# Eight-head cross-attention followed by a quantised gated feed-forward layer

A Trainium2 kernel in raw Bass, and a series of changes to it. Each change is traced through the code, then its result is given.

Every engine runs the same loop over steps `m` from -32 to 341, and constants such as `PE_M` or `ACT_M` say at which step it does each piece of work. TensorE scores 128 attention units twice: once for the row maxima that VectorE reduces, and again with the maxima added, for ScalarE's exponentials and the weighted sums. The maxima are split into three BF16 parts, transposed in a PSUM bank and copied to `mt`, while the FFN weights are averaged, rounded and transposed in between. Semaphores alone order the engines; on TensorE, `take` makes its caller wait for the previous reader of a shared bank, `psG` or `psU`. An engine stopped at one step issues nothing of its later steps, so the step constants decide whether the waits can be met.

## The inputs

The reference program's inputs, by name, type and shape:

~~~text
x: float32 [16, 64, 256]
ctx_2048: float32 [16, 64, 256]
L0_xattn_gamma: float32 []
L0_ffn_w_gate: float32 [1024, 256]
L0_ffn_w_up: float32 [1024, 256]
L0_ffn_w_down: float32 [256, 1024]
L0_ffn_ln_weight: float32 [1024]
~~~

## The kernel

This version passes the check below. Parts that the changes do not touch are left out, as marked.

~~~python
from contextlib import ExitStack
import concourse.bass as bass
from concourse import mybir
ALU = mybir.AluOpType
ACT = mybir.ActivationFunctionType
AX = mybir.AxisListType
F32 = mybir.dt.float32
BF16 = mybir.dt.bfloat16
F16 = mybir.dt.float16
P = 128
B, D, L = 16, 64, 256
HEADS = 8
DH = D // HEADS
ROWS = B * D
T = ROWS // P
BH = P // DH
HALF = BH // 2
HID = 1024
PARTS = 3
REP = DH * PARTS
STACK = REP * PARTS
STACK_M = STACK + PARTS
A_BANKS = 3
MBUF = 4
QT, LT, KC = L // P, L // P, L // P
IC = HID // P
NBUF = 3
LAG = 14
RING = 8
GROUP = 4
SCALE = float(DH) ** -0.5
EPS = 1e-5
RMS_EPS = 1e-6
QP = 127.0
HALF_LOW = 1536.0
ROUND = 12582912.0 + 0x6600
N_W = float(HID * L)
DMA = 16
PE_CTX, PE_M, PE_OTR, PE_RET, PE_ATR = 15, 23, 66, 70, 82
PE_G0, PE_G1, PE_HTR0, PE_HTR1, PE_DOWN = 86, 88, 105, 107, 113
ACT_CTX0, ACT_CTX, ACT_M, ACT_O, ACT_AQ, ACT_AT = -18, 16, 23, 61, 79, 82
ACT_T0, ACT_T1, ACT_SQ, ACT_HQ, ACT_H0, ACT_H1 = 84, 88, 92, 101, 108, 114
DVE_DEN, DVE_NORM, DVE_X1, DVE_LN, DVE_AGGR, DVE_XN, DVE_AMAX = 66, 66, 67, 68, 70, 74, 74
DVE_GU0, DVE_H0, DVE_GU1, DVE_H1, DVE_HMAX, DVE_OUT = 88, 88, 89, 89, 96, 113
POOL_M, DVE_M, DVE_MAX, POOL_RSTD = 23, 22, (0, 1), 77
POOL_A, POOL_HW0, POOL_HW1, POOL_CR, POOL_H = 84, 97, 97, 100, 103
SP_OUT = 115
QK_AT = (-25, 34, 59, 75, 92, 108, 124)
LOAD_AT = (19, 51, 74, 100, 134, 168, 208)
DVE_STAT, POOL_XHAT, ACT_QK1, POOL_QK1, ACT_QK2, POOL_QK3, QK_STORE = -13, -3, -6, 4, 7, 14, 15
SP_W, ACT_LNW, SP_X3 = (27, 48), 42, 55
ACT_WS, PE_W, DVE_W = (12, 50, 68), (24, 51, 71), (25, 52, 71)
POOL_WQ, DVE_WQ = (43, 60, 78), (48, 57, 78)
WB_AT, WB_LAG, WB_BANK, WB_DVE = (49, 53, 59, 63, 80, 84), 0, (1, 1, 1, 1, 0, 0), (0, 0, 0, 1, 0, 1)
PE_OTR_HALF, ACT_O_HALF, DVE_HALF, LAST_FILL = 54, 47, 51, (1, 3, 4, 10, 7, 1)
G1_LATE, DVE_HW6, DVE_MAX6, B_THREE = 4, 71, 81, 12
BANK_CTX, BANK_M, BANK_OTR, BANK_RET, BANK_ATR, BANK_HTR0, BANK_DOWN = 1, 1, 0, 0, 1, 0, 0
FIRST = -BH
HEAD_WORK, A_WORK, A_FILL, MT_FILL = 14, 5, 3, 3
A_LATE = 46
A_PAIRS = (15, 18, 20, 23, 26, 28, 31, 33)
PE_M0, ACT_M0, DVE_M0 = 28, 25, 26
PE_M1, ACT_M1, DVE_M1 = 42, 43, 38
B_FILL, A_SIDE, B_SIDE = (0, 0, 0, 1, 4, 0, 0, 0), 8, 8
PV_LAG = 2
PERIOD = 2 * BH
LAST = (PERIOD * (T - 1) + SP_OUT) // 2 + 2
N = BH * T
def tile_at(m, r):
    u, rest = divmod(m - r, PERIOD)
    return u if rest == 0 and 0 <= u < T else None
def ffn_at(m, r, c):
    u = tile_at(m, r)
    if c == 0:
        return u
    return T - 2 if tile_at(m, r + G1_LATE) == T - 2 else None if u == T - 2 else u
def split_at(m, r):
    return QK_AT.index(m - r) + 1 if m - r in QK_AT else None
def half_at(m, r):
    k, rest = divmod(m - r, PERIOD // 2)
    return k if rest == 0 and 0 <= k < 2 * T else None
def unit(n):
    t, i = divmod(n, BH)
    return t, i, HALF * (i // HALF) + 2 * (i % GROUP) + (i % HALF) // GROUP
def a_slot(n):
    return A_PAIRS[n // 2] + n % 2 if n < BH else max(A_LATE + n - BH, 2 * n)
A_AT = {a_slot(n): n for n in range(N)}
assert list(A_AT) == sorted(A_AT) and len(A_AT) == N
def a_unit(n):
    return unit(n)[2] if n >= BH else HALF * (n // HALF) + n % HALF // 2 + GROUP * (n % 2)
def before(n, home):
    return 1 + max([-1] + [k for k in range(n) if home(k) is home(n)])
def b_unit(s):
    return s if s >= BH else s // GROUP * GROUP + (0, 2, 1, 3)[s % GROUP]
def build(nc, x, ctx_in, gamma, w_gate, w_up, w_down, ln_weight, out):
    q_scratch = nc.dram_tensor("q_scratch", (T, DH, PARTS, BH, L), BF16, kind="Internal").ap()
    k_scratch = nc.dram_tensor("k_scratch", (T, PARTS, DH, BH, L), BF16, kind="Internal").ap()
# ... lines 98 to 100 left out
    with ExitStack() as ctx:
        def sb(name, shape, dt=F32):
            return ctx.enter_context(nc.sbuf_tensor(name, shape, dt))
        def ps(name):
            return ctx.enter_context(nc.psum_tensor(name, [P, 512], F32))
        def sem(name):
            return ctx.enter_context(nc.semaphore(name))
# ... lines 108 to 137 left out
        rden = sb("rden", [P, 2, QT, HALF])
        on = sb("on", [P, QT, 2, HALF, DH])
        x1 = sb("x1", [P, 2, L])
        stats2 = sb("stats2", [P, 6])
        mv2 = sb("mv2", [P, 2])
        rstd2 = sb("rstd2", [P, 1])
        xn = sb("xn", [P, L])
        aq = sb("aq", [P, L])
        aT = sb("aT", [P, KC, P], BF16)
        a_max = sb("a_max", [P, 1])
        a_inv = sb("a_inv", [P, 1])
        a_sig = sb("a_sig", [P, 1])
        wsum = sb("wsum", [P, 3])
        wmean = sb("wmean", [P, 3])
        winv = sb("winv", [P, 3])
        whalf = sb("whalf", [P, 1])
        tscale = sb("tscale", [P, 1])
        hscale = sb("hscale", [P, 1])
        hscale2 = sb("hscale2", [P, 1])
        hscale127 = sb("hscale127", [P, 1])
        th = sb("th", [P, 2, 512])
        k_strips = th[:, :, :].rearrange("p c (j l) -> p (c j) l", l=L)
        gu = sb("gu", [P, 2, 512])
        h = sb("h", [P, HID])
        unused = sb("unused", [P, HID * L // P])
# ... lines 163 to 252 left out
        s_st = [sem("out_stored0"), sem("out_stored1")]
        s_ws = sem("w_abs_sums")
        s_wt = sem("w_totals")
        s_wm = sem("w_means")
        s_wr = sem("w_rounded")
        s_wq = sem("w_limited")
        s_wtr = sem("w_transposed")
        s_wT = sem("wT_act")
        s_wTd = sem("wT_dve")
        s_dve = sem("dve_chain")
        s_pool = sem("pool_chain")
        block = ctx.enter_context(nc.Block())
        def low(rows):
            return rows.bitcast(F16)[:, 0::2]
        def half_bank(bank):
            return bank[:, :].bitcast(F16)
        def gate_up(u, c):
            return ((psA[0], psA[1]), (psA[2], psB[1]))[c] if u == T - 1 else (psG, psU)
        def b_bank(s):
            if s < BH:
                return (psB[0], psB[1], psG)[s % 3]
            return (psB[0], psB[1], psA[2])[s % 3] if s >= N - B_THREE else psB[s % 2]
        def otr_bank(u):
            return psA[1] if u == T - 1 else banks[BANK_OTR]
        def ret_bank(u):
            return psA[2] if u == T - 1 else banks[BANK_RET]
        def atr_bank(u):
            return psO if u == T - 1 else banks[BANK_ATR]
        def htr_bank(u, c):
            return (psA[0], psO)[c] if u == T - 1 else banks[BANK_HTR0]
        def down_bank(u):
            return psA[1] if u == T - 1 else banks[BANK_DOWN]
        def sum_bank(t, half):
            return psA[0] if (t, half) == (T - 1, 1) else psO
        def w_rows(k):
            w, r = divmod(k, 2)
            src = half_bank(banks[WB_BANK[k]])
            if w < 2:
                return wgT[:, w, :, 512 * r:512 * (r + 1)], src.rearrange("p (a b) -> p a b", a=KC)
            return wdT[:, 4 * r:4 * r + 4, :].rearrange("p a b -> p (a b)"), src
        WB = {m: k for k, m in enumerate(WB_AT)}
        def store(eng, t, k, c):
            src, dst = ((k_parts, k_scratch[t, c]), (q_parts, q_scratch[t, :, c]))[k]
            eng.dma_start(dst.rearrange("d b l -> b d l"), src[:, t, c, :]).then_inc(s_parts[t - 1], DMA)
        def first_rest(eng, t, k):
            eng.wait_ge(s_p1, 2 * t + k - 1)
            eng.tensor_tensor(rest[:, t % 2, k, :], (c_sb[:, t, :], xhat[:, t % 4, :])[k],
                              (k_parts, q_parts)[k][:, t, 0, :], ALU.subtract).then_inc(s_r1, 1)
        def split_max(eng, k, link):
            eng.wait_ge(s_red, HALF * (k + 1))
            if k >= 2:
                eng.wait_ge(s_mt, k - 1)
            worst, part = mneg[:, k % MBUF, :], m_parts[:, k % 2]
            link(eng.tensor_copy(part[:, 0, :], worst))
            link(eng.tensor_tensor(mrest[:, k % 2, :], worst, part[:, 0, :], ALU.subtract))
            link(eng.tensor_copy(part[:, 1, :], mrest[:, k % 2, :]))
            eng.tensor_tensor(part[:, 2, :], mrest[:, k % 2, :], part[:, 1, :], ALU.subtract).then_inc(s_ms, 1)
        def third_part(eng, t, k):
            eng.wait_ge(s_p2, 2 * t + k - 1)
            part = (k_parts, q_parts)[k]
            eng.tensor_tensor(part[:, t, 2, :], rest[:, t % 2, k, :], part[:, t, 1, :], ALU.subtract).then_inc(s_p3, 1)
        def weighted(u):
            return w_sb[:, 0, 0:HID] if u == T - 1 else hw
        def weigh(eng, u, c):
            eng.wait_ge(s_h, 2 * u + c + 1)
            if 0 < u < T - 1:
                eng.wait_ge(s_hq, u)
            elif u == 0:
                eng.wait_ge(s_lnw, 2 * DMA)
            half = slice(c * 512, (c + 1) * 512)
            eng.tensor_tensor(weighted(u)[:, half], h[:, half], lnw[:, half], ALU.mult).then_inc(s_hw, 1)
        def load_k(eng, t, a, units):
            rows = k_scratch[t, :, :, units].rearrange("c d b l -> (c d) (b l)")
            eng.dma_start(k_stack[a:STACK:PARTS, t % NBUF, units].rearrange("p b l -> p (b l)"),
                          rows).then_inc(s_stack[t % NBUF], DMA)
        def load_q(eng, t, c, units):
            rows = q_scratch[t, :, :, units].rearrange("d a b l -> (d a) (b l)")
            eng.dma_start(q_stack[REP * c:REP * (c + 1), t % NBUF, units].rearrange("p b l -> p (b l)"),
                          rows).then_inc(s_stack[t % NBUF], DMA)
        def x_group(t):
            return t if t < 2 else 2 + t // 4
        def load_x(eng, g):
            eng.dma_start(c_sb[:, g, :], ctx_rows[g].rearrange("g p l -> p g l")).then_inc(s_c[x_group(g.start)], DMA)
            eng.dma_start(x_sb[:, g, :], x_rows[g].rearrange("g p l -> p g l")).then_inc(s_x[x_group(g.start)], DMA)
        def load_w(eng, k):
            w = (w_gate, w_up, w_down)[k]
            eng.dma_start(w_sb[:, k, :].rearrange("p (c n) -> p c n", c=w.shape[0] // P),
                          w.rearrange("(c p) n -> p c n", p=P)).then_inc(s_w[k], DMA)
        def max_at(m, r, early):
            k = half_at(m, r)
            return early.index(m) if m in early else k if k and k >= 2 else None
        def load_ones(eng):
            eng.wait_ge(s_rows, 1)
            eng.dma_start(k_stack[STACK:STACK_M].rearrange("p g b l -> p (g b) l"),
                          one_rows[:, :].unsqueeze(1).to_broadcast([PARTS, NBUF * BH, L])).then_inc(s_ones, DMA)
        @block.sync
        def _(sp):
            for t in range(2):
                sp.dma_start(c_sb[:, t, :], ctx_rows[t]).then_inc(s_c[t], DMA)
                sp.dma_start(x_sb[:, t, :], x_rows[t]).then_inc(s_x[t], DMA)
            load_w(sp, 0)
            load_x(sp, slice(2, 4))
            for m in range(2 * FIRST, 2 * LAST):
                if m == SP_X3:
                    load_x(sp, slice(4, T))
                t = split_at(m, QK_STORE)
                if t is not None:
                    for c in range(PARTS):
                        for k in range(1 if t == 1 else 0, 2):
                            sp.wait_ge((s_p1, s_p2, s_p3)[c], 2 * t + k - 1)
                            store(sp, t, k, c)
                if m in LOAD_AT:
                    t = LOAD_AT.index(m) + 1
                    units = slice(0, BH)
                    if t > NBUF:
                        sp.wait_ge(s_b, BH * (t - NBUF + 1))
                    sp.wait_ge(s_parts[t - 1], 2 * PARTS * DMA)
                    for c in range(PARTS):
                        load_k(sp, t, c, units)
                    if t > 1:
                        for c in range(PARTS):
                            load_q(sp, t, c, units)
                if m in SP_W:
                    load_w(sp, SP_W.index(m) + 1)
                k = half_at(m, ACT_M)
                if k and k >= 2:
                    t, half = divmod(k, 2)
                    sp.wait_ge(s_mtsb, k + 1)
                    sp.dma_start(q_stack[STACK:STACK_M, t % NBUF, half * HALF:(half + 1) * HALF, :]
                                 .rearrange("c b (q l) -> c (b q) l", q=QT), mt[0:PARTS * HALF * QT, k % 2, :]).then_inc(s_mrow[half], DMA)
                u = tile_at(m, SP_OUT)
                if u is not None:
                    sp.wait_ge(s_out, u + 1)
                    sp.dma_start(out_rows[u], y_sb[:, u % 2, :]).then_inc(s_st[u % 2], DMA)
            for i in range(2):
                sp.wait_ge(s_st[i], DMA * (T // 2))
        @block.tensor
        def _(pe):
            read = {}
            def take(bank, reader, count):
                if bank in read:
                    pe.wait_ge(*read[bank])
                elif banks[bank] is psG:
                    pe.wait_ge(s_exp, BH)
                read[bank] = (reader, count)
            def keep_clock(count):
                for _ in range(count):
                    pe.matmul(psB[0][:, :], aT[:, 0, :], wgT[:, 0, 0, 0:512], start=True, stop=True)
            a_banks = psA + [psO]
            def a_home(n):
                return a_banks[n % (A_BANKS + 1)] if n < BH else psA[n % A_BANKS]
            def b_home(s):
                return b_bank(s)
            def a_free(n):
                if before(n, a_home):
                    pe.wait_ge(s_red, before(n, a_home))
            def b_free(s):
                if before(s, b_home):
                    pe.wait_ge(s_exp, before(s, b_home))
                if b_home(s) is psA[2]:
                    pe.wait_ge(s_red, N)
            def idle_work(count):
                for _ in range(count):
                    pe.matmul(psB[0][:, 0:KC * P], aT[:, 0, :], aT[:, :, :].rearrange("p a b -> p (a b)"), start=True, stop=True)
            def side_work(bank, strip_row):
                rows = slice(32 * strip_row, 32 * strip_row + 32)
                pe.matmul(bank[:, :], aT[rows, 0, :], aT[rows].rearrange("p a b -> p (a b)").unsqueeze(1)
                          .to_broadcast([32, 2, KC * P]), start=True, stop=True)
            def strips(bh):
                rows = slice(32 * (bh // GROUP), 32 * (bh // GROUP) + 32)
                return xhat[rows, 0, :], k_strips[rows, bh % GROUP, :]
            def turn_h(u):
                pe.wait_ge(s_hq, u + 1)
                take(BANK_HTR0, s_hT, u + 1)
                for ic in range(IC):
                    mm = pe.transpose(half_bank(banks[BANK_HTR0])[:, ic * P:(ic + 1) * P],
                                      low(hq[:, ic * P:(ic + 1) * P]), ident_h[:, :])
                mm.then_inc(s_htr, 1)
            def down(u):
                if u < T - 1:
                    take(BANK_DOWN, s_out, u + 1)
                if u == 0:
                    pe.wait_ge(s_wT, WB_DVE.count(0))
                    pe.wait_ge(s_wTd, WB_DVE.count(1))
                for ic in range(IC):
                    if ic == 0 and u == T - 1:
# ... lines 439 to 441 left out
                    mm = pe.matmul(down_bank(u)[:, 0:L], hT[:, ic, :], wdT[:, ic, :], start=(ic == 0), stop=(ic == IC - 1))
                mm.then_inc(s_y, 1)
            pe.wait_ge(s_aT0, 1)
            idle_work(HEAD_WORK)
            pe.wait_ge(s_ident, 3)
            for m in range(2 * FIRST, 2 * LAST):
                n, after = divmod(m, 2)
                k = A_AT.get(m)
                if k is not None and k < BH and k % 2 == 0:
                    if k == 0:
                        idle_work(A_WORK)
                        pe.wait_ge(s_xhat0, 1)
                    if k < 2 * GROUP:
                        pe.wait_ge(s_km, k // 2 + 1)
                    a_free(k)
                    a_free(k + 1)
                    for qt in range(QT):
                        for j in range(2):
                            q, kk = strips(a_unit(k + j))
                            mm = pe.matmul(a_home(k + j)[:, qt * L:(qt + 1) * L], q[:, qt * P:(qt + 1) * P], kk,
                                           start=True, stop=True)
                            if qt == QT - 1:
                                mm.then_inc(s_a, 1)
                        if k < A_SIDE:
                            for j in range(2):
                                side_work(psB[j], 2 + j)
                    if m < PE_M0:
                        idle_work(A_FILL)
                if k is not None and k >= BH:
                    t, i, bh = unit(k)
                    if i == 0:
                        pe.wait_ge(s_stack[t % NBUF], 2 * PARTS * DMA * ((t + NBUF - 1) // NBUF))
                    a_free(k)
                    for qt in range(QT):
                        mm = pe.matmul(a_home(k)[:, qt * L:(qt + 1) * L],
                                       q_stack[0:STACK, t % NBUF, bh, qt * P:(qt + 1) * P],
                                       k_stack[0:STACK, t % NBUF, bh, :], start=True, stop=True)
                    mm.then_inc(s_a, 1)
                b = n - LAG
                if after and 0 <= b < BH and b % 2 == 0:
                    b_free(b)
                    for _ in range(B_FILL[b // 2]):
                        pe.matmul(b_home(b)[:, 0:KC * P], aT[:, 0, :], aT[:, :, :].rearrange("p a b -> p (a b)"), start=True, stop=True)
                    b_free(b + 1)
                    for lt in range(LT):
                        for j in range(2):
                            q, kk = strips(unit(b_unit(b + j))[2])
                            pe.matmul(b_home(b + j)[:, lt * L:(lt + 1) * L], kk[:, lt * P:(lt + 1) * P], q,
                                      start=(lt == 0), stop=False)
                        if 0 < b < B_SIDE:
                            side_work(psU, 2)
                    if b % HALF == 0:
                        pe.wait_ge(s_mtsb, b // HALF + 1)
                    for j in range(2):
                        bank = b_home(b + j)[:, :].rearrange("p (a q l) -> p q a l", a=LT, q=QT)
                        for qt in range(QT):
                            i = QT * (unit(b_unit(b + j))[2] % HALF) + qt
                            mm = pe.matmul(bank[:, qt], pick[:, i:i + 1].to_broadcast([STACK, P]),
                                           mt[:, b // HALF, :].unsqueeze(1).to_broadcast([STACK, LT, P]), start=False, stop=(qt == QT - 1))
                        mm.then_inc(s_b, 1)
                if after and BH <= b < N:
                    t, i, bh = unit(b)
                    if b == BH:
                        pe.wait_ge(s_ones, DMA)
                    if i % HALF == 0:
                        pe.wait_ge(s_mrow[i // HALF], DMA * t)
                    b_free(b)
                    for lt in range(LT):
                        mm = pe.matmul(b_home(b)[:, lt * L:(lt + 1) * L],
                                       k_stack[:, t % NBUF, bh, lt * P:(lt + 1) * P],
                                       q_stack[:, t % NBUF, bh, :], start=True, stop=True)
                    mm.then_inc(s_b, 1)
                g = (n - LAG - PV_LAG) // GROUP
                if after and (n - LAG - PV_LAG) % GROUP == GROUP - 1 and 0 <= g < N // GROUP:
# ... lines 516 to 518 left out
                    if i == 0:
                        pe.wait_ge(s_vt, 2 * (t + 1))
                        if t == 0:
                            pe.wait_ge(s_red, BH)
                        if t:
                            pe.wait_ge(s_oev, t)
                    if sum_bank(t, half) is psA[0]:
                        pe.wait_ge(s_red, N)
                    for lt in range(LT):
                        for j in range(GROUP):
                            mm = pe.matmul(sum_bank(t, half)[32 * j:32 * (j + 1), half * L:(half + 1) * L],
                                           vt[:, t % 2, lt, half * GROUP + j, par, :],
                                           probs[:, (GROUP * g + j) % RING, lt * L:(lt + 1) * L],
                                           start=(par == 0 and lt == 0), stop=(par == 1 and lt == LT - 1))
                    mm.then_inc(s_pv, 1)
                t = tile_at(m, PE_CTX)
                if t is not None:
                    take(BANK_CTX, s_vt, 2 * (t + 1))
                    pe.wait_ge(s_c[x_group(t)], DMA)
                    for lt in range(LT):
                        mm = pe.transpose(banks[BANK_CTX][:, lt * P:(lt + 1) * P], c_sb[:, t, lt * P:(lt + 1) * P], ident[:, :])
                    mm.then_inc(s_ctr, 1)
                k = max_at(m, PE_M, (PE_M0, PE_M1))
                if k is not None:
                    take(BANK_M, s_mtsb, k + 1)
                    pe.wait_ge(s_ms, k + 1)
                    pe.transpose(banks[BANK_M][0:PARTS * HALF * QT, 0:P // 2].bitcast(BF16),
                                 m_parts[:, k % 2].rearrange("p c n -> p (c n)"), ident_b[:, :]).then_inc(s_mt, 1)
                    if k == 0:
                        idle_work(MT_FILL)
                if m in PE_W:
                    w = PE_W.index(m)
                    take(1, s_wm, w + 1)
                    pe.wait_ge(s_ws, w + 1)
                    pe.matmul(psU[:, 0:1], ones[:, :], wsum[:, w:w + 1], start=True, stop=True).then_inc(s_wt, 1)
                if m in WB:
                    k = WB[m]
                    bank = half_bank(banks[WB_BANK[k]])
                    take(WB_BANK[k], (s_wT, s_wTd)[WB_DVE[k]], WB_DVE[:k + 1].count(WB_DVE[k]))
                    w, r = divmod(k, 2)
                    pe.wait_ge(s_wq, w + 1)
                    for j in range(8):
                        if w < 2:
                            kc, row = divmod(j, 4)
                            at = (4 * r + row) * L + kc * P
                        else:
                            ic, hc = 4 * r + j // 2, j % 2
                            at = hc * HID + ic * P
                        mm = pe.transpose(bank[:, j * P:(j + 1) * P], low(w_sb[:, w, at:at + P]), ident_h[:, :])
                    mm.then_inc(s_wtr, 1)
                if tile_at(m, PE_OTR_HALF) == T - 1:
                    pe.wait_ge(s_red, N)
                    pe.wait_ge(s_oev, T)
                    for k in range(2):
                        mm = pe.transpose(otr_bank(T - 1)[:, k * P:(k + 1) * P], o_sb[:, k * P:(k + 1) * P], ident[:, :])
                    mm.then_inc(s_otr, 1)
                u = tile_at(m, PE_OTR)
                if u is not None:
# ... lines 577 to 583 left out
                    for k in range(0 if u < T - 1 else 2, 4):
                        mm = pe.transpose(otr_bank(u)[:, k * P:(k + 1) * P], o_sb[:, k * P:(k + 1) * P], ident[:, :])
                    mm.then_inc(s_otr, 1)
                u = tile_at(m, PE_RET)
                if u is not None:
# ... lines 589 to 593 left out
                    for qt in range(QT):
                        mm = pe.transpose(ret_bank(u)[:, qt * P:(qt + 1) * P],
                                          on[:, qt].rearrange("p a b d -> p (a b d)"), ident[:, :])
                    mm.then_inc(s_ret, 1)
                u = tile_at(m, PE_ATR)
                if u is not None:
# ... lines 600 to 604 left out
                    for kc in range(KC):
                        mm = pe.transpose(half_bank(atr_bank(u))[:, kc * P:(kc + 1) * P], low(aq[:, kc * P:(kc + 1) * P]), ident_h[:, :])
                    mm.then_inc(s_atr, 1)
                for c, r in ((0, PE_G0), (1, PE_G1)):
                    u = ffn_at(m, r, c)
                    if u is not None:
                        if c == 0:
                            pe.wait_ge(s_aT, u + 1)
                            pe.wait_ge(s_wT, WB_DVE[:4].count(0))
                            pe.wait_ge(s_wTd, WB_DVE[:4].count(1))
                        if (u, c) == (T - 1, 1):
                            pe.wait_ge(s_exp, N)
                        for w, bank, done, reader in ((0, gate_up(u, c)[0], s_g, s_gu), (1, gate_up(u, c)[1], s_u, s_h)):
                            if u < T - 1:
                                take(w, reader, 2 * u + c + 1)
                            for kc in range(KC):
                                mm = pe.matmul(bank[:, :], aT[:, kc, :], wgT[:, w, kc, c * 512:(c + 1) * 512],
                                               start=(kc == 0), stop=(kc == KC - 1))
                            mm.then_inc(done, 1)
                        if (u, c) == (T - 1, 1):
                            keep_clock(LAST_FILL[2])
# ... lines 626 to 632 left out
                for c, r in ((0, PE_HTR0), (1, PE_HTR1)):
                    if tile_at(m, r) == T - 1:
                        pe.wait_ge((s_hq_last, s_hq)[c], (1, T)[c])
                        for j in range(4):
                            ic = 4 * c + j
                            mm = pe.transpose(half_bank(htr_bank(T - 1, c))[:, j * P:(j + 1) * P],
                                              low(hq[:, ic * P:(ic + 1) * P]), ident_h[:, :])
                        mm.then_inc(s_htr, 1)
                u = tile_at(m, PE_DOWN)
                if u is not None and u != T - 2:
                    down(u)
        @block.scalar
        def _(act):
            def square(u):
                if u:
                    act.wait_ge(s_cr, u)
                if u < T - 1:
                    act.wait_ge(s_h, 2 * u + 2)
                    act.activation(unused[:, 0:HID], h[:, :], ACT.Square, accum_out=ssq[:, 0:1]).then_inc(s_ssq, 1)
                else:
                    for c in range(2):
                        act.wait_ge(s_h, 2 * u + c + 1)
                        act.activation(unused[:, c * 512:(c + 1) * 512], h[:, c * 512:(c + 1) * 512], ACT.Square,
                                       accum_out=ssq[:, c:c + 1]).then_inc(s_ssq, 1)
            def round_h(u):
                act.wait_ge(s_hsig, u + 1)
                if u:
                    act.wait_ge(s_htr, u)
                first = 0 if u < T - 1 else HID // 2
                act.activation(hq[:, first:HID], weighted(u)[:, first:HID], ACT.Identity, bias=ROUND,
                               scale=h_sig[:, 0:1]).then_inc(s_hq, 1)
            def copy_h(u):
                act.wait_ge(s_htr, u + 1)
                if u:
                    act.wait_ge(s_y, u)
                act.activation(hT[:, :, :].rearrange("p a b -> p (a b)"), half_bank(banks[BANK_HTR0]),
                               ACT.Identity, bias=-HALF_LOW).then_inc(s_hT, 1)
            load_ones(act)
            for m in range(2 * FIRST, 2 * LAST):
                n, after = divmod(m, 2)
                b = n - LAG
                if after and 0 <= b < N:
# ... lines 675 to 677 left out
                    bank = b_bank(b)
                    act.activation(probs[:, b_unit(b) % RING, :], bank[:, :], ACT.Exp, scale=SCALE).then_inc(s_exp, 1)
                t = split_at(m, ACT_QK1)
                if t is not None:
                    act.wait_ge(s_c[x_group(t)], DMA)
                    act.activation(k_parts[:, t, 0, :], c_sb[:, t, :], ACT.Copy).then_inc(s_p1, 1)
                    act.wait_ge(s_xhat, t)
# ... lines 685 to 691 left out
                if t == 1:
                    for c in range(PARTS):
                        act.wait_ge((s_p1, s_p2, s_p3)[c], 2 * t - 1)
                        store(act, t, 0, c)
                if m == LOAD_AT[0]:
                    act.wait_ge(s_parts[0], 2 * PARTS * DMA)
                    for c in range(PARTS):
                        load_q(act, 1, c, slice(0, BH))
                if m == ACT_LNW:
                    act.dma_start(lnw[:, :], ln_weight.partition_broadcast(P)).then_inc(s_lnw, DMA)
                    act.dma_start(gam[:, :], gamma.partition_broadcast(P)).then_inc(s_lnw, DMA)
                if m in ACT_WS:
                    k = ACT_WS.index(m)
                    act.wait_ge(s_w[k], DMA)
                    act.activation(unused[:, :], w_sb[:, k, :], ACT.Abs,
                                   accum_out=wsum[:, k:k + 1]).then_inc(s_ws, 1)
                    act.wait_ge(s_ws, k + 1)
                k = max_at(m, ACT_M, (ACT_M0, ACT_M1))
                if k is not None:
                    act.wait_ge(s_mt, k + 1)
                    if k == 0:
                        act.wait_ge(s_pick, 2)
                    elif k == 2 or k == 3:
                        act.wait_ge(s_b, HALF * (k - 1))
                    elif k >= 4:
                        act.wait_ge(s_mrow[k % 2], DMA * (k // 2 - 1))
                    act.activation(mt[0:PARTS * HALF * QT, k % 2, :], banks[BANK_M][0:PARTS * HALF * QT, 0:P // 2].bitcast(BF16),
                                   ACT.Copy).then_inc(s_mtsb, 1)
                if tile_at(m, ACT_O_HALF) == T - 1:
# ... lines 721 to 772 left out
                if tile_at(m, ACT_H1) == T - 1:
                    act.wait_ge(s_htr, T + 1)
                    act.wait_ge(s_y, T - 1)
                    act.activation(hT[:, IC // 2:IC, :].rearrange("p a b -> p (a b)"),
                                   half_bank(htr_bank(T - 1, 1))[:, 0:HID // 2], ACT.Identity, bias=-HALF_LOW).then_inc(s_hT, 1)
                t = 0 if m == ACT_CTX0 else tile_at(m, ACT_CTX) or None
                if t is not None:
# ... lines 780 to 790 left out
            def link(ins):
                links[0] += 1
                ins.then_inc(s_dve, 1)
                dve.wait_ge(s_dve, links[0])
            def sums(u):
                return otr_bank(u)[:, :].rearrange("p (a q b d) -> p a q b d", a=2, q=QT, d=2 * DH)
            def normalise(u, a):
                dve.tensor_tensor(on[:, :, a], sums(u)[:, a, :, :, 0:DH],
                                  rden[:, a].unsqueeze(3).to_broadcast([P, QT, HALF, DH]), ALU.mult).then_inc(s_on, 1)
            def max_h(u):
                dve.wait_ge(s_hw, 2 * u + 2)
                if u:
                    dve.wait_ge(s_hsig, u)
                dve.tensor_reduce(h_max[:, :], weighted(u)[:, :], AX.X, ALU.max, apply_absolute_value=True).then_inc(s_hmax, 1)
            def scale_h(u):
                dve.wait_ge(s_hmax, u + 1)
                dve.wait_ge(s_cr, u + 1)
                link(dve.tensor_scalar(h_inv[:, :], h_max[:, :], cr127[:, 0:1], EPS / QP, ALU.mult, ALU.max))
                link(dve.reciprocal(h_rec[:, :], h_inv[:, :]))
                dve.wait_ge(s_hq, u)
                dve.wait_ge(s_out, u - 1)
                dve.tensor_tensor(h_sig[:, :], h_rec[:, :], cr[:, :], ALU.mult).then_inc(s_hsig, 1)
                dve.tensor_tensor(yscale[:, u % 2:u % 2 + 1], h_inv[:, :], wmean[:, 2:3], ALU.mult).then_inc(s_ysc, 1)
            def out_tile(u):
                dve.wait_ge(s_y, u + 1)
                dve.wait_ge(s_ysc, u + 1)
                if u >= 2:
                    dve.wait_ge(s_st[u % 2], DMA * (u // 2))
                dve.scalar_tensor_tensor(out=y_sb[:, u % 2, :], in0=down_bank(u)[:, 0:L], scalar=yscale[:, u % 2:u % 2 + 1],
                                         in1=x1[:, u % 2, :], op0=ALU.mult, op1=ALU.add).then_inc(s_out, 1)
# ... lines 821 to 989 left out
        def _(pool):
            links = [0]
            def link(ins):
                links[0] += 1
                ins.then_inc(s_pool, 1)
                pool.wait_ge(s_pool, links[0])
# ... lines 996 to 1003 left out
            pool.memset(one_rows[:, :], 1.0).then_inc(s_rows, 1)
            pool.memset(ones[:, :], 1.0).then_inc(s_const, 1)
            pool.wait_ge(s_vt0, 1)
            for i in range(2):
                for b in range(2):
                    pool.memset(vt[:, b, :, :, i, 2 * DH * i + DH:2 * DH * i + DH + 1], 1.0).then_inc(s_vt0, 1)
            def k_of_strip(j):
                pool.tensor_scalar(k_strips[:, j, :], c_sb[:, 0, :], strip[:, j:j + 1], 0.0, ALU.mult, ALU.add).then_inc(s_km, 1)
            def inverse(t):
                pool.wait_ge(s_xvar, t + 1)
                link(pool.tensor_scalar(rstd[:, t:t + 1], mv[:, t, 1:2], 1.0, EPS, ALU.mult, ALU.add))
                pool.tensor_tensor(rstd[:, t:t + 1], rstd[:, t:t + 1], neg_half[:, t:t + 1], ALU.pow).then_inc(s_rstd, 1)
            pool.wait_ge(s_const, 3)
            pool.wait_ge(s_strip, 1)
            pool.wait_ge(s_c[0], DMA)
            k_of_strip(0)
            inverse(0)
# ... lines 1021 to 1023 left out
            for m in range(2 * FIRST, 2 * LAST):
# ... lines 1025 to 1040 left out
                    for k in range(2):
                        third_part(pool, t, k)
                t = split_at(m, POOL_QK1)
                if t is not None:
                    pool.wait_ge(s_xhat, t)
                    for k in range(2):
                        if t >= 3:
                            pool.wait_ge(s_p3, 2 * t + k - 5)
                        first_rest(pool, t, k)
                if m in POOL_WQ:
                    k = POOL_WQ.index(m)
                    pool.wait_ge(s_wm, k + 1)
                    pool.tensor_scalar(w_sb[:, k, :], w_sb[:, k, :], winv[:, k:k + 1], ROUND, ALU.mult,
                                       ALU.add).then_inc(s_wr, 1)
                k = half_at(m, POOL_M)
                if k and k not in DVE_MAX:
                    split_max(pool, k, link)
                u = tile_at(m, POOL_RSTD)
                if u is not None:
                    pool.wait_ge(s_var2, u + 1)
                    link(pool.tensor_scalar(rstd2[:, :], mv2[:, 1:2], 1.0, EPS, ALU.mult, ALU.add))
                    pool.tensor_tensor(rstd2[:, :], rstd2[:, :], neg_half[:, 0:1], ALU.pow).then_inc(s_rstd2, 1)
                u = tile_at(m, POOL_A)
                if u is not None:
                    if u < T - 1:
# ... lines 1066 to 1108 left out
_INS = ["x", "ctx_2048", "L0_xattn_gamma", "L0_ffn_w_gate", "L0_ffn_w_up", "L0_ffn_w_down", "L0_ffn_ln_weight"]
def kernel(**inputs):
# ... lines 1111 to 1116 left out
    for name in _INS:
        a = _np.ascontiguousarray(inputs[name])
        arrays[f"in_{name}_dram"] = a
        args.append(nc.dram_tensor(f"in_{name}_dram", a.shape, _mybir.dt.from_np(a.dtype), kind="ExternalInput").ap())
    args.append(nc.dram_tensor("out_0_dram", (B, D, L), F32, kind="ExternalOutput").ap())
# ... lines 1122 to 1125 left out
~~~

## The check

Each version is built for the chip and then run in the instruction-level simulator with its race detector on. The run must end, and the outputs must be finite and agree with the reference within bounds. A version can fail by a data race (a PSUM bank conflict among them), a semaphore race, a deadlock, NaN or inf, wrong values, a read of memory that it has not written, or a refusal by the build. The simulator fills memory that was never written with NaN and refuses most reads of bytes that still belong to an earlier tile.

## Change 1, to the kernel above

This one passes the check and is taken as given; a later change starts from it.

~~~diff
--- before.py
+++ after.py
@@ -49,8 +49,8 @@
 LOAD_AT = (19, 51, 74, 100, 134, 168, 208)
 DVE_STAT, POOL_XHAT, ACT_QK1, POOL_QK1, ACT_QK2, POOL_QK3, QK_STORE = -13, -3, -6, 4, 7, 14, 15
 SP_W, ACT_LNW, SP_X3 = (27, 48), 42, 55
-ACT_WS, PE_W, DVE_W = (12, 50, 68), (24, 51, 71), (25, 52, 71)
-POOL_WQ, DVE_WQ = (43, 60, 78), (48, 57, 78)
+ACT_WS, PE_W, DVE_W = (12, 52, 68), (24, 53, 71), (25, 53, 71)
+POOL_WQ, DVE_WQ = (43, 60, 78), (48, 55, 78)
 WB_AT, WB_LAG, WB_BANK, WB_DVE = (49, 53, 59, 63, 80, 84), 0, (1, 1, 1, 1, 0, 0), (0, 0, 0, 1, 0, 1)
 PE_OTR_HALF, ACT_O_HALF, DVE_HALF, LAST_FILL = 54, 47, 51, (1, 3, 4, 10, 7, 1)
 G1_LATE, DVE_HW6, DVE_MAX6, B_THREE = 4, 71, 81, 12
@@ -60,7 +60,7 @@
 A_LATE = 46
 A_PAIRS = (15, 18, 20, 23, 26, 28, 31, 33)
 PE_M0, ACT_M0, DVE_M0 = 28, 25, 26
-PE_M1, ACT_M1, DVE_M1 = 42, 43, 38
+PE_M1, ACT_M1, DVE_M1 = 43, 44, 38
 B_FILL, A_SIDE, B_SIDE = (0, 0, 0, 1, 4, 0, 0, 0), 8, 8
 PV_LAG = 2
 PERIOD = 2 * BH
~~~

## Change 2, to the kernel above

This one passes the check and is taken as given; some later changes start from it.

~~~diff
--- before.py
+++ after.py
@@ -36,32 +36,32 @@
 ROUND = 12582912.0 + 0x6600
 N_W = float(HID * L)
 DMA = 16
-PE_CTX, PE_M, PE_OTR, PE_RET, PE_ATR = 15, 23, 66, 70, 82
+PE_CTX, PE_M, PE_OTR, PE_RET, PE_ATR = 11, 21, 66, 70, 82
 PE_G0, PE_G1, PE_HTR0, PE_HTR1, PE_DOWN = 86, 88, 105, 107, 113
-ACT_CTX0, ACT_CTX, ACT_M, ACT_O, ACT_AQ, ACT_AT = -18, 16, 23, 61, 79, 82
+ACT_CTX0, ACT_CTX, ACT_M, ACT_O, ACT_AQ, ACT_AT = -30, 13, 20, 61, 79, 82
 ACT_T0, ACT_T1, ACT_SQ, ACT_HQ, ACT_H0, ACT_H1 = 84, 88, 92, 101, 108, 114
 DVE_DEN, DVE_NORM, DVE_X1, DVE_LN, DVE_AGGR, DVE_XN, DVE_AMAX = 66, 66, 67, 68, 70, 74, 74
 DVE_GU0, DVE_H0, DVE_GU1, DVE_H1, DVE_HMAX, DVE_OUT = 88, 88, 89, 89, 96, 113
 POOL_M, DVE_M, DVE_MAX, POOL_RSTD = 23, 22, (0, 1), 77
 POOL_A, POOL_HW0, POOL_HW1, POOL_CR, POOL_H = 84, 97, 97, 100, 103
-SP_OUT = 115
-QK_AT = (-25, 34, 59, 75, 92, 108, 124)
-LOAD_AT = (19, 51, 74, 100, 134, 168, 208)
-DVE_STAT, POOL_XHAT, ACT_QK1, POOL_QK1, ACT_QK2, POOL_QK3, QK_STORE = -13, -3, -6, 4, 7, 14, 15
-SP_W, ACT_LNW, SP_X3 = (27, 48), 42, 55
-ACT_WS, PE_W, DVE_W = (12, 50, 68), (24, 51, 71), (25, 52, 71)
-POOL_WQ, DVE_WQ = (43, 60, 78), (48, 57, 78)
-WB_AT, WB_LAG, WB_BANK, WB_DVE = (49, 53, 59, 63, 80, 84), 0, (1, 1, 1, 1, 0, 0), (0, 0, 0, 1, 0, 1)
-PE_OTR_HALF, ACT_O_HALF, DVE_HALF, LAST_FILL = 54, 47, 51, (1, 3, 4, 10, 7, 1)
+SP_OUT = 118
+QK_AT = (-25, 34, 57, 75, 92, 108, 124)
+LOAD_AT = (19, 52, 70, 89, 135, 153, 197)
+DVE_STAT, POOL_XHAT, ACT_QK1, POOL_QK1, ACT_QK2, POOL_QK3, QK_STORE = -14, -4, -6, 3, 7, 15, 12
+SP_W, ACT_LNW, SP_X3 = (35, 47), 42, 54
+ACT_WS, PE_W, DVE_W = (3, 4, 48, 52, 65, 69), (29, 54, 72), (33, 54, 72)
+POOL_WQ, DVE_WQ = (39, 69, 78), (48, 57, 77)
+WB_AT, WB_LAG, WB_BANK, WB_DVE = (49, 56, 59, 64, 80, 84), 0, (1, 1, 1, 1, 0, 0), (0, 0, 1, 0, 0, 1)
+PE_OTR_HALF, ACT_O_HALF, DVE_HALF, LAST_FILL = 54, 47, 51, (0, 2, 6, 20, 7, 3)
 G1_LATE, DVE_HW6, DVE_MAX6, B_THREE = 4, 71, 81, 12
 BANK_CTX, BANK_M, BANK_OTR, BANK_RET, BANK_ATR, BANK_HTR0, BANK_DOWN = 1, 1, 0, 0, 1, 0, 0
 FIRST = -BH
-HEAD_WORK, A_WORK, A_FILL, MT_FILL = 14, 5, 3, 3
-A_LATE = 46
+HEAD_WORK, A_WORK, A_FILL, MT_FILL = 14, 5, 3, 0
+A_LATE = 44
 A_PAIRS = (15, 18, 20, 23, 26, 28, 31, 33)
-PE_M0, ACT_M0, DVE_M0 = 28, 25, 26
-PE_M1, ACT_M1, DVE_M1 = 42, 43, 38
-B_FILL, A_SIDE, B_SIDE = (0, 0, 0, 1, 4, 0, 0, 0), 8, 8
+PE_M0, ACT_M0, DVE_M0 = 28, 4, 26
+PE_M1, ACT_M1, DVE_M1 = 38, 37, 37
+B_FILL, A_SIDE, B_SIDE = (0, 0, 0, 0, 0, 0, 0, 0), 0, (0, 0)
 PV_LAG = 2
 PERIOD = 2 * BH
 LAST = (PERIOD * (T - 1) + SP_OUT) // 2 + 2
@@ -147,7 +147,7 @@
         a_max = sb("a_max", [P, 1])
         a_inv = sb("a_inv", [P, 1])
         a_sig = sb("a_sig", [P, 1])
-        wsum = sb("wsum", [P, 3])
+        wsum = sb("wsum", [P, 6])
         wmean = sb("wmean", [P, 3])
         winv = sb("winv", [P, 3])
         whalf = sb("whalf", [P, 1])
@@ -416,8 +416,8 @@
                     pe.matmul(psB[0][:, 0:KC * P], aT[:, 0, :], aT[:, :, :].rearrange("p a b -> p (a b)"), start=True, stop=True)
             def side_work(bank, strip_row):
                 rows = slice(32 * strip_row, 32 * strip_row + 32)
-                pe.matmul(bank[:, :], aT[rows, 0, :], aT[rows].rearrange("p a b -> p (a b)").unsqueeze(1)
-                          .to_broadcast([32, 2, KC * P]), start=True, stop=True)
+                zero = aT[rows].rearrange("p a b -> p (a b)").bitcast(F32)
+                pe.matmul(bank[:, 0:2 * P], zero, zero.unsqueeze(1).to_broadcast([32, 2, P]), start=True, stop=True)
             def strips(bh):
                 rows = slice(32 * (bh // GROUP), 32 * (bh // GROUP) + 32)
                 return xhat[rows, 0, :], k_strips[rows, bh % GROUP, :]
@@ -488,7 +488,7 @@
                             q, kk = strips(unit(b_unit(b + j))[2])
                             pe.matmul(b_home(b + j)[:, lt * L:(lt + 1) * L], kk[:, lt * P:(lt + 1) * P], q,
                                       start=(lt == 0), stop=False)
-                        if 0 < b < B_SIDE:
+                        if B_SIDE[0] <= b < B_SIDE[1]:
                             side_work(psU, 2)
                     if b % HALF == 0:
                         pe.wait_ge(s_mtsb, b // HALF + 1)
@@ -549,8 +549,10 @@
                 if m in PE_W:
                     w = PE_W.index(m)
                     take(1, s_wm, w + 1)
-                    pe.wait_ge(s_ws, w + 1)
-                    pe.matmul(psU[:, 0:1], ones[:, :], wsum[:, w:w + 1], start=True, stop=True).then_inc(s_wt, 1)
+                    pe.wait_ge(s_ws, 2 * w + 2)
+                    for i in range(2):
+                        mm = pe.matmul(psU[:, 0:1], ones[:, :], wsum[:, 2 * w + i:2 * w + i + 1], start=(i == 0), stop=(i == 1))
+                    mm.then_inc(s_wt, 1)
                 if m in WB:
                     k = WB[m]
                     bank = half_bank(banks[WB_BANK[k]])
@@ -701,11 +703,13 @@
                     act.dma_start(lnw[:, :], ln_weight.partition_broadcast(P)).then_inc(s_lnw, DMA)
                     act.dma_start(gam[:, :], gamma.partition_broadcast(P)).then_inc(s_lnw, DMA)
                 if m in ACT_WS:
-                    k = ACT_WS.index(m)
+                    i = ACT_WS.index(m)
+                    k, part = divmod(i, 2)
+                    piece = slice(part * HID, (part + 1) * HID)
                     act.wait_ge(s_w[k], DMA)
-                    act.activation(unused[:, :], w_sb[:, k, :], ACT.Abs,
-                                   accum_out=wsum[:, k:k + 1]).then_inc(s_ws, 1)
-                    act.wait_ge(s_ws, k + 1)
+                    act.activation(unused[:, piece], w_sb[:, k, piece], ACT.Abs,
+                                   accum_out=wsum[:, i:i + 1]).then_inc(s_ws, 1)
+                    act.wait_ge(s_ws, i + 1)
                 k = max_at(m, ACT_M, (ACT_M0, ACT_M1))
                 if k is not None:
                     act.wait_ge(s_mt, k + 1)
@@ -1050,6 +1054,8 @@
                 if m in POOL_WQ:
                     k = POOL_WQ.index(m)
                     pool.wait_ge(s_wm, k + 1)
+                    if k == 0:
+                        pool.wait_ge(s_ms, 2)
                     pool.tensor_scalar(w_sb[:, k, :], w_sb[:, k, :], winv[:, k:k + 1], ROUND, ALU.mult,
                                        ALU.add).then_inc(s_wr, 1)
                 k = half_at(m, POOL_M)
~~~

## Change 3, on top of change 1

~~~diff
--- before.py
+++ after.py
@@ -36,9 +36,9 @@
 ROUND = 12582912.0 + 0x6600
 N_W = float(HID * L)
 DMA = 16
-PE_CTX, PE_M, PE_OTR, PE_RET, PE_ATR = 15, 23, 66, 70, 82
+PE_CTX, PE_M, PE_OTR, PE_RET, PE_ATR = 11, 21, 66, 70, 82
 PE_G0, PE_G1, PE_HTR0, PE_HTR1, PE_DOWN = 86, 88, 105, 107, 113
-ACT_CTX0, ACT_CTX, ACT_M, ACT_O, ACT_AQ, ACT_AT = -18, 16, 23, 61, 79, 82
+ACT_CTX0, ACT_CTX, ACT_M, ACT_O, ACT_AQ, ACT_AT = -18, 14, 20, 61, 79, 82
 ACT_T0, ACT_T1, ACT_SQ, ACT_HQ, ACT_H0, ACT_H1 = 84, 88, 92, 101, 108, 114
 DVE_DEN, DVE_NORM, DVE_X1, DVE_LN, DVE_AGGR, DVE_XN, DVE_AMAX = 66, 66, 67, 68, 70, 74, 74
 DVE_GU0, DVE_H0, DVE_GU1, DVE_H1, DVE_HMAX, DVE_OUT = 88, 88, 89, 89, 96, 113
@@ -60,8 +60,8 @@
 A_LATE = 46
 A_PAIRS = (15, 18, 20, 23, 26, 28, 31, 33)
 PE_M0, ACT_M0, DVE_M0 = 28, 25, 26
-PE_M1, ACT_M1, DVE_M1 = 43, 44, 38
-B_FILL, A_SIDE, B_SIDE = (0, 0, 0, 1, 4, 0, 0, 0), 8, 8
+PE_M1, ACT_M1, DVE_M1 = 41, 42, 38
+B_FILL = (0, 0, 0, 1, 4, 0, 0, 0)
 PV_LAG = 2
 PERIOD = 2 * BH
 LAST = (PERIOD * (T - 1) + SP_OUT) // 2 + 2
@@ -262,6 +262,7 @@
         s_dve = sem("dve_chain")
         s_pool = sem("pool_chain")
         block = ctx.enter_context(nc.Block())
+        HALF_ROWS = {0: slice(P // 2, P), 1: slice(0, P // 2)}
         def low(rows):
             return rows.bitcast(F16)[:, 0::2]
         def half_bank(bank):
@@ -414,10 +415,10 @@
             def idle_work(count):
                 for _ in range(count):
                     pe.matmul(psB[0][:, 0:KC * P], aT[:, 0, :], aT[:, :, :].rearrange("p a b -> p (a b)"), start=True, stop=True)
-            def side_work(bank, strip_row):
-                rows = slice(32 * strip_row, 32 * strip_row + 32)
+            def side_work(bank, bh):
+                rows = HALF_ROWS[bh // HALF]
                 pe.matmul(bank[:, :], aT[rows, 0, :], aT[rows].rearrange("p a b -> p (a b)").unsqueeze(1)
-                          .to_broadcast([32, 2, KC * P]), start=True, stop=True)
+                          .to_broadcast([P // 2, 2, KC * P]), start=True, stop=True)
             def strips(bh):
                 rows = slice(32 * (bh // GROUP), 32 * (bh // GROUP) + 32)
                 return xhat[rows, 0, :], k_strips[rows, bh % GROUP, :]
@@ -462,9 +463,8 @@
                                            start=True, stop=True)
                             if qt == QT - 1:
                                 mm.then_inc(s_a, 1)
-                        if k < A_SIDE:
-                            for j in range(2):
-                                side_work(psB[j], 2 + j)
+                        if m < PE_M0:
+                            side_work(psB[0], a_unit(k))
                     if m < PE_M0:
                         idle_work(A_FILL)
                 if k is not None and k >= BH:
@@ -488,8 +488,8 @@
                             q, kk = strips(unit(b_unit(b + j))[2])
                             pe.matmul(b_home(b + j)[:, lt * L:(lt + 1) * L], kk[:, lt * P:(lt + 1) * P], q,
                                       start=(lt == 0), stop=False)
-                        if 0 < b < B_SIDE:
-                            side_work(psU, 2)
+                        if 0 < b and m < PE_M1:
+                            side_work(psU, unit(b_unit(b))[2])
                     if b % HALF == 0:
                         pe.wait_ge(s_mtsb, b // HALF + 1)
                     for j in range(2):
~~~

The change moves the context and maximum transposes and their copies earlier, and gives `side_work` 64 rows opposite the strips in use. Two things are to be checked: whether `side_work` uses rows apart from the live `strips` and writes `psB[0]` and `psU` only while they hold nothing live, and whether VectorE can raise `s_red` to 24 without first needing the `s_wt` that TensorE signals after waiting on `s_ms`.

`HALF_ROWS` gives rows 64 to 127 for units 0 to 7 and rows 0 to 63 for the others, always the half that `strips` does not read. `psB[0]` receives no score before step 29. The `psU` calls fall at steps 33 and 37, after the `s_mtsb` wait of step 29 and before `PE_M1` = 41, so nothing live is lost.

In step 53 the wait for `s_ms` 3 stands above `PE_W`, which raises `s_wt` to 2, and `s_ms` 3 needs `s_red` 24, whose unit 23 has slot 53. A VectorE that takes its total at `DVE_W` = 53 before reducing unit 23 closes a circle there. Step 26 comes first.

At step 23 pair 6 has `a_unit(6)` = 3, so its side matmul writes all of `psB[0]` from rows 64 to 127. At step 26 pair 8 has `a_unit(8)` = 8 and writes the same bank from rows 0 to 63. The newest score that the waits between them cover is unit 5, through `s_red` 6 in `a_free(9)`, issued at step 20. The Trainium skill's page "PSUM — Partial Sum Buffer" requires software to keep different row tiles off one bank at once. No semaphore wait orders these two writes.

Verdict: it fails with a data race.

Result: the version failed with a data race.

~~~text
PsumBankConflict: PSUM bank conflict (core 0): PE WRITE(psB0) and the earlier PE WRITE(psB0) both use PSUM bank 3, partitions 0-31, and nothing orders them: the earlier instruction is PE instruction #54 and engine PE is only synchronized with PE instructions through #44. PSUM collision: two Tensor Engine matmuls from different row tiles (stationary operands at SBUF partitions 64 and 0, tiling mode 64x128) write the same PSUM bank quadrant (partitions 0-127 and 0-127) without ordering. The PE array runs different row tiles of one tiling mode concurrently; on trn2 this is NRT error 1004 (PSUM_COLLISION) at 4 or more fp32 columns per matmul and silently wrong sums at 1-2 columns. Order the two with a semaphore wait, or put them on different banks. (neuron-cc's scheduler fences such pairs, in a pass concourse does not run; Tile serializes the accesses to each PSUM bank.)
[cut]
~~~

## Change 4, on top of change 2

~~~diff
--- before.py
+++ after.py
@@ -350,8 +350,8 @@
             for t in range(2):
                 sp.dma_start(c_sb[:, t, :], ctx_rows[t]).then_inc(s_c[t], DMA)
                 sp.dma_start(x_sb[:, t, :], x_rows[t]).then_inc(s_x[t], DMA)
+            load_x(sp, slice(2, 4))
             load_w(sp, 0)
-            load_x(sp, slice(2, 4))
             for m in range(2 * FIRST, 2 * LAST):
                 if m == SP_X3:
                     load_x(sp, slice(4, T))
@@ -373,6 +373,8 @@
                         for c in range(PARTS):
                             load_q(sp, t, c, units)
                 if m in SP_W:
+                    if m == SP_W[0]:
+                        sp.wait_ge(s_stack[1], 2 * PARTS * DMA)
                     load_w(sp, SP_W.index(m) + 1)
                 k = half_at(m, ACT_M)
                 if k and k >= 2:
@@ -410,7 +412,7 @@
                 if before(s, b_home):
                     pe.wait_ge(s_exp, before(s, b_home))
                 if b_home(s) is psA[2]:
-                    pe.wait_ge(s_red, N)
+                    pe.wait_ge(s_red, HALF if s < BH else N)
             def idle_work(count):
                 for _ in range(count):
                     pe.matmul(psB[0][:, 0:KC * P], aT[:, 0, :], aT[:, :, :].rearrange("p a b -> p (a b)"), start=True, stop=True)
@@ -457,7 +459,7 @@
                     a_free(k + 1)
                     for qt in range(QT):
                         for j in range(2):
-                            q, kk = strips(a_unit(k + j))
+                            q, kk = strips(unit(k + j)[2])
                             mm = pe.matmul(a_home(k + j)[:, qt * L:(qt + 1) * L], q[:, qt * P:(qt + 1) * P], kk,
                                            start=True, stop=True)
                             if qt == QT - 1:
~~~

The change reorders early loads, makes SP wait on `s_stack[1]` before the second weight, splits the `psA[2]` wait in `b_free`, and picks first-tile score strips by `unit` instead of `a_unit`. Two things are to be checked: whether each `s_km` wait covers every `k_strips` slot its pair reads, and whether each maximum lands in the `mneg` column of the unit TensorE scored.

`k_of_strip(j)` writes `k_strips[:, j, :]` and adds one to `s_km`; Pool calls `k_of_strip(0)` first. For `k < 2 * GROUP` TensorE waits for `k // 2 + 1`, so the pair at step 15 waits for 1. `strips` picks slot `bh % GROUP`. In the version it starts from, `a_unit` gave units 0 and 4, both slot 0. Now `unit(0)[2]` is 0 but `unit(1)[2]` is 2, so the matmul for `j` = 1 reads slot 2, on rows 0 to 31, into `psA[1]`. The count 1 is met by slot 0 alone, and `s_xhat0` is the wait for `xhat`. TensorE thus reads slot 2 of `th` with no wait on Pool's write of it.

`pick` later selects row `QT * (unit(b_unit(b + j))[2] % HALF) + qt`, so maxima have to be stored by head. VectorE's reduction is in lines left out, and `a_unit` itself is unaltered. A column chosen by `a_unit(1)` = 4 would receive the maxima of unit 2, a second fault. The read of slot 2 is met first, because it produces the very scores that such a maximum would be reduced from.

Verdict: it fails with a data race.

Result: the version failed with a data race.

~~~text
RaceCondition: Single-core race (core 0)
READ(th) without proper synchronization with prior op WRITE(th) which is Pool instruction #22, but this READ is only synchronized with Pool instructions through #20.
Prior Instruction I-3494 :  PL TensorScalarPtr out=[dt.float32@th_set+512:[[1024, 128], [1, 256]]] in=[dt.float32@c_sb_set:[[2048, 128], [1, 256]], dt.float32@strip_set+2:[[4, 128], [1, 1]], 0] op0=AluOpType.mult reverse0=False op1=AluOpType.add reverse1=False apply_transpose=False is_tensor_scalar_addr=False is_scalar_tensor_tensor=False is_tensor_tensor_scan=False negate_second_output=False  update:S[k_of_strip_made]++1
[cut]
~~~

## Change 5, on top of change 2

~~~diff
--- before.py
+++ after.py
@@ -350,8 +350,8 @@
             for t in range(2):
                 sp.dma_start(c_sb[:, t, :], ctx_rows[t]).then_inc(s_c[t], DMA)
                 sp.dma_start(x_sb[:, t, :], x_rows[t]).then_inc(s_x[t], DMA)
+            load_x(sp, slice(2, 4))
             load_w(sp, 0)
-            load_x(sp, slice(2, 4))
             for m in range(2 * FIRST, 2 * LAST):
                 if m == SP_X3:
                     load_x(sp, slice(4, T))
@@ -373,6 +373,8 @@
                         for c in range(PARTS):
                             load_q(sp, t, c, units)
                 if m in SP_W:
+                    if m == SP_W[0]:
+                        sp.wait_ge(s_stack[1], 2 * PARTS * DMA)
                     load_w(sp, SP_W.index(m) + 1)
                 k = half_at(m, ACT_M)
                 if k and k >= 2:
@@ -416,8 +418,8 @@
                     pe.matmul(psB[0][:, 0:KC * P], aT[:, 0, :], aT[:, :, :].rearrange("p a b -> p (a b)"), start=True, stop=True)
             def side_work(bank, strip_row):
                 rows = slice(32 * strip_row, 32 * strip_row + 32)
-                zero = aT[rows].rearrange("p a b -> p (a b)").bitcast(F32)
-                pe.matmul(bank[:, 0:2 * P], zero, zero.unsqueeze(1).to_broadcast([32, 2, P]), start=True, stop=True)
+                pe.matmul(bank[:, :], aT[rows, 0, :], aT[rows].rearrange("p a b -> p (a b)").unsqueeze(1)
+                          .to_broadcast([32, 2, KC * P]), start=True, stop=True)
             def strips(bh):
                 rows = slice(32 * (bh // GROUP), 32 * (bh // GROUP) + 32)
                 return xhat[rows, 0, :], k_strips[rows, bh % GROUP, :]
~~~

The change loads tiles 2 and 3 before the first weight, makes SP wait on `s_stack[1]` before the second weight, and returns `side_work` to BF16 operands over a full bank. Two things are to be checked: whether `s_stack[1]` reaches its full count without work that SP issues after the wait, and whether any `side_work` call that `A_SIDE` and `B_SIDE` admit writes a bank without live data.

SP waits at step 35 for `s_stack[1]` 96. For tile 1 SP issues three `load_k` transfers at step 19, worth 48, and ScalarE issues three `load_q` transfers at its own step 19, worth 48; tile 4, the next user of that semaphore, loads at 89. Both sides first need `s_parts[0]` 96: three Q stores by SP at step -13 and three K stores by ScalarE. On its way to step 19 ScalarE needs `s_w[0]` at steps 3 and 4, whose load SP issues ahead of its loop, and `s_mt` 1 at step 4. TensorE raises that at step 28, having waited on `s_c[0]`, `s_xhat0`, `s_km`, `s_red`, `s_vt` and `s_ms`. What SP issues after the wait is the second and third weights, `SP_X3` at 54, later tiles, maxima rows and outputs. None of it feeds those steps. The reordered loads use separate semaphores, `s_c[2]`, `s_x[2]` and `s_w[0]`.

`A_SIDE` is 0, and `if k < A_SIDE` is false for every `k` from 0 up. `B_SIDE` is `(0, 0)`, so `B_SIDE[0] <= b < B_SIDE[1]` is never true. The printed lines hold no other call of `side_work`, so its new operands write no bank at all.

Verdict: it passes the check.

Result: the version passed the check.
